# A change to a kernel

A Trainium2 kernel in raw Bass. Each change is traced through the code before it is run; then its result is given, and at the end why.

## The inputs

The reference program's inputs, by name, type and shape:

~~~text
x: float32 [16, 64, 256]
ctx_2048: float32 [16, 64, 256]
L0_xattn_wq: float32 [256, 256]
L0_xattn_bq: float32 [256]
L0_xattn_wkv: float32 [512, 256]
L0_xattn_bkv: float32 [512]
L0_xattn_wp: float32 [256, 256]
L0_xattn_bp: float32 [256]
L0_ffn_gate_weight: float32 [8, 256]
L0_ffn_gate_w: float32 [8, 176, 256]
L0_ffn_up_w: float32 [8, 176, 256]
L0_ffn_down_w: float32 [8, 256, 176]
L0_ffn_sh_gate_w: float32 [352, 256]
L0_ffn_sh_up_w: float32 [352, 256]
L0_ffn_sh_down_w: float32 [256, 352]
L1_xattn_Wq: float32 [256, 2048]
L1_xattn_Wk: float32 [256, 2048]
L1_xattn_Wv: float32 [256, 2048]
L1_xattn_Wo: float32 [2048, 256]
L1_ffn_W: float32 [256, 256]
L1_ffn_b: float32 [256]
L1_ffn_lora_A: float32 [8, 16, 256]
L1_ffn_lora_B: float32 [8, 256, 16]
L1_ffn_gate_w: float32 [8, 256]
L1_ffn_gate_b: float32 [8]
L2_xattn_Wh: float32 [2, 128, 128]
L2_xattn_wg_w: float32 [256, 256]
L2_xattn_wo_w: float32 [256, 256]
L2_xattn_gn_gamma: float32 [256]
L2_xattn_gn_beta: float32 [256]
L2_ffn_Wg: float32 [256, 8]
L2_ffn_W1: float32 [8, 256, 704]
L2_ffn_W3: float32 [8, 256, 704]
L2_ffn_W2: float32 [8, 704, 256]
L3_ffn_W_q: float32 [256, 128]
L3_ffn_keys: float32 [2, 64, 64]
L3_ffn_down_embed: float32 [512, 256]
L3_ffn_up_embed: float32 [512, 256]
L3_ffn_gate_w: float32 [256, 1024]
L3_ffn_up_w: float32 [256, 1024]
L3_ffn_down_w: float32 [1024, 256]
~~~

## The kernel

This version passes the check below. Parts that the changes do not touch are left out, as marked.

~~~python
import itertools
from contextlib import ExitStack, contextmanager
import concourse.bass as bass
import numpy as np
from concourse import mybir
F32 = mybir.dt.float32
I32 = mybir.dt.int32
U32 = mybir.dt.uint32
ALU = mybir.AluOpType
ACT = mybir.ActivationFunctionType
AX = mybir.AxisListType
P = 128
T = 1024
D = 256
KB = D // P
NT = T // P
SEQ = 64
SEQS = T // SEQ
LOADED = 16
# ... lines 20 to 23 left out
EXPERTS = 8
TILES = 2 * T // P + EXPERTS - 1
# ... lines 26 to 29 left out
class Chain:
    def __init__(self, eng, sem, passed):
        self.eng, self.sem, self.passed, self.base, self.n = eng, sem, passed, 0, 0
    def step(self, ins):
        ins.then_inc(self.sem, 1)
        self.n += 1
        self.eng.wait_ge(self.sem, self.base + self.n)
    def mark(self, ins):
        ins.then_inc(self.sem, 1)
        self.n += 1
    def wait(self):
        self.eng.wait_ge(self.sem, self.base + self.n)
# ... lines 42 to 53 left out
        self.base, self.n = start + trips * per, 0
class Core:
    def __init__(self, nc, ctx, dram):
        self.nc, self.ctx, self.dram = nc, ctx, dram
# ... lines 58 to 60 left out
    def sb(self, name, shape, dt=F32):
        return self.ctx.enter_context(self.nc.sbuf_tensor(name, shape, dt))
# ... lines 63 to 79 left out
    def take(self, *dims, dt=F32, rows=P):
        n = int(np.prod(dims))
        assert self.at + n <= self.width, (self.at, n, self.width)
        ap = self.buf[0:rows, self.at:self.at + n]
        self.at += n
        if dt != F32:
            ap = ap.bitcast(dt)
        if len(dims) > 1:
            names = "abcde"[:len(dims)]
            ap = ap.rearrange(f"p ({' '.join(names)}) -> p {' '.join(names)}",
                              **{c: d for c, d in zip(names[1:], dims[1:])})
        return ap
def bc(ap, axis, n):
    shape = list(ap.shape)
    return ap.unsqueeze(axis).broadcast_to(shape[:axis] + [n] + shape[axis:])
def shared(nc, ctx, dram):
    k = Core(nc, ctx, dram)
    k.X = k.sb("X", [P, NT, D])
    k.CTXT = k.sb("CTXT", [P, KB, T])
    k.XNT = k.sb("XNT", [P, KB, T])
    k.xs = [k.sb(f"xs{p}", [P, D]) for p in (0, 1)]
    k.xT = [k.sb(f"xT{p}", [P, KB, P]) for p in (0, 1)]
    k.st = [k.sb(f"st{p}", [P, 6]) for p in (0, 1)]
    k.mv = [k.sb(f"mv{p}", [P, 2]) for p in (0, 1)]
    k.ve = [k.sb(f"ve{p}", [P, 1]) for p in (0, 1)]
    k.rstd = [k.sb(f"rstd{p}", [P, 1]) for p in (0, 1)]
    k.ident = k.sb("ident", [P, P])
    k.ones = k.sb("ones", [P, P])
    k.tri = k.sb("tri", [P, P])
# ... lines 109 to 115 stand in the diff
    k.strip1 = k.sb("strip1", [P, 4])
    k.col8 = k.sb("col8", [P, 4, 32])
    k.strips = k.sb("strips", [P, 2, 4, 4])
    k.strip_ok = k.sem("strip_ok")
    k.bank = k.ctx.enter_context(nc.psum_tensor("bank", [P, 8, 512], F32))
    k.big = k.sb("big", [P, 38200])
    k.arena_buf, k.early, k.late = k.big[:, 0:16200], k.big[:, 16200:29400], k.big[:, 29400:38200]
    k.sh_g, k.sh_u, k.sh_d = k.sb("shared_g", [P, KB, 352]), k.sb("shared_u", [P, KB, 352]), k.sb("shared_d", [P, 3, D])
    k.gates = k.sb("gates", [P, 2, KB, EXPERTS])
    k.bias0 = k.sb("bias0", [P, D + 4])
    k.moe, k.moe_at = None, None
    k.x_tile = k.sem("x_tile")
# ... lines 128 to 139 left out
def constants(k):
    def pool(e):
        e.memset(k.ident[:, :], 0.0).then_inc(k.const, 1)
        e.memset(k.ones[:, :], 1.0).then_inc(k.const, 1)
        e.memset(k.tri[:, :], 1.0).then_inc(k.const, 1)
# ... lines 145 to 151 stand in the diff
        e.iota(k.slot_no[:, :], pattern=[[1, TILES]], base=0, channel_multiplier=0,
               allow_small_or_imprecise_dtypes=True).then_inc(k.const, 1)
        e.wait_ge(k.const, 9)
        e.affine_select(out=k.ident[:, :], in_=k.ident[:, :], compare_op=ALU.not_equal, fill=1.0,
                        base=0, pattern=[[-1, P]], channel_multiplier=1).then_inc(k.const, 1)
        e.affine_select(out=k.tri[:, :], in_=k.tri[:, :], compare_op=ALU.is_ge, fill=0.0,
                        base=-1, pattern=[[1, P]], channel_multiplier=-1).then_inc(k.const, 1)
        e.affine_select(out=k.lower[:, :, :], in_=k.lower[:, :, :], compare_op=ALU.is_ge, fill=0.0,
                        base=-1, pattern=[[1, EXPERTS], [-1, EXPERTS]], channel_multiplier=0)\
# ... lines 161 to 166 left out
        e.affine_select(out=k.strips[:, 0], in_=k.strips[:, 0], compare_op=ALU.is_ge, fill=0.0, base=0,
                        pattern=[[-32, 4], [-8, 4]], channel_multiplier=1)
        e.affine_select(out=k.strips[:, 1], in_=k.strips[:, 1], compare_op=ALU.not_equal, fill=1.0, base=0,
                        pattern=[[-32, 4], [-1, 4]], channel_multiplier=1)
        e.affine_select(out=k.col8[:, :, :], in_=k.col8[:, :, :], compare_op=ALU.is_ge, fill=0.0, base=0,
                        pattern=[[-8, 4], [1, 32]], channel_multiplier=0).then_inc(k.strip_ok, 1)
        e.wait_ge(k.strip_ok, 2)
        e.affine_select(out=k.strips[:, 0], in_=k.strips[:, 0], compare_op=ALU.is_ge, fill=0.0, base=7,
                        pattern=[[32, 4], [8, 4]], channel_multiplier=-1)
        e.affine_select(out=k.col8[:, :, :], in_=k.col8[:, :, :], compare_op=ALU.is_ge, fill=0.0, base=7,
                        pattern=[[8, 4], [-1, 32]], channel_multiplier=0).then_inc(k.strip_ok, 1)
# ... lines 178 to 189 left out
    return dict(pool=pool, pe=pe, act=act, dve=dve)
# ... lines 191 to 211 left out
def ln_tiles_dve(e, k, ch, at0, free=None, then=None):
# ... lines 213 to 238 left out
    ch.step(e.tensor_reduce(am, src, AX.X, ALU.max, apply_absolute_value=True))
# ... lines 240 to 249 left out
def attention_qdq(k, l):
    H, HD = 16, 16
    HP, RG, R = H // 2, 4, 32
    at0 = 8 * l
    done0 = LOADED + 8 * l
    A = Arena(k.arena_buf, 16200)
    W = Arena(k.early, 3472)
# ... lines 257 to 268 left out
    mx, ri = [A.take(H) for _ in (0, 1)], [A.take(H) for _ in (0, 1)]
# ... lines 270 to 273 left out
    S = {n: k.sem("a0_" + n) for n in per_tile + ("wq_ld", "wk_ld", "wp_ld", "w_dq", "w_ps", "w_sb", "hd", "p_sb",
                                                 "pt_ps", "pt_sb")}
# ... lines 276 to 281 left out
    def sp(e):
        e.dma_start(wn[0], g["wq"]).then_inc(S["wq_ld"], 16)
        e.dma_start(bqk, g["bqk"]).then_inc(S["wk_ld"], 16)
        e.dma_start(wk, g["wkT"]).then_inc(S["wk_ld"], 16)
        e.dma_start(k.CTXT[:, :, :], g["ctxT"]).then_inc(k.ctx_ld, 16)
        e.dma_start(wv, g["wvT"]).then_inc(S["wk_ld"], 16)
        for dst, src in ((wn[1], g["wp"]), (bv, g["bv"]),
                         (bp, g["bp"].partition_broadcast(P))):
            e.dma_start(dst, src).then_inc(S["wp_ld"], 16)
    def pool(e):
# ... lines 292 to 297 left out
        e.affine_select(out=head, in_=head, compare_op=ALU.is_ge, fill=0.0, base=0,
                        pattern=[[-HD, RG * 2]], channel_multiplier=1).then_inc(k.masks, 1)
        e.wait_ge(k.masks, masks0 + 4)
        e.affine_select(out=head, in_=head, compare_op=ALU.is_ge, fill=0.0, base=HD - 1,
                        pattern=[[HD, RG * 2]], channel_multiplier=-1).then_inc(k.masks, 1)
# ... lines 303 to 306 left out
        for p in (0, 1):
            e.affine_select(out=ones[p], in_=ones[p], compare_op=ALU.is_ge, fill=0.0, base=0,
                            pattern=[[0, H], [-SEQ, 2]], channel_multiplier=1).then_inc(k.masks, 1)
        e.wait_ge(k.masks, masks0 + 9)
        for p in (0, 1):
            e.affine_select(out=ones[p], in_=ones[p], compare_op=ALU.is_ge, fill=0.0, base=SEQ - 1,
                            pattern=[[0, H], [SEQ, 2]], channel_multiplier=-1).then_inc(k.masks, 1)
# ... lines 314 to 334 left out
    def dve(e):
        ch = k.chain(e, "dve")
# ... lines 337 to 343 left out
        def maxima(t):
# ... lines 345 to 349 left out
            e.tensor_tensor(pr[p], s, bc(m, 3, SEQ), ALU.subtract).then_inc(S["d_sb"], 1)
# ... lines 351 to 358 left out
        def result(t):
            e.wait_ge(S["y_ps"], t + 1)
            e.wait_ge(S["x_pre"], t + 1)
            e.tensor_tensor(k.X[:, t, :], k.X[:, t, :], k.bank[:, V, D:2 * D], ALU.add).then_inc(k.x_tile, 1)
# ... lines 363 to 371 left out
        e.tensor_tensor(bkm, bc(odd, 1, KB), bc(bqk[:, 2:4], 2, 2), ALU.mult).then_inc(S["hd"], 1)
        normalise(1)
        e.wait_ge(k.x_tile, done0)
# ... lines 375 to 456 left out
    def pe(e):
# ... lines 458 to 485 left out
        def values(t):
            if t >= 3:
                e.wait_ge(k.x_tile, done0 + t - 2)
# ... lines 489 to 534 left out
        def result(t):
# ... lines 536 to 539 left out
            mm(e, bank[:, V, D:2 * D], [(oT[t % 2][:, kb], wT[1][:, kb]) for kb in range(KB)]).then_inc(S["y_ps"], 1)
# ... lines 541 to 570 left out
    return dict(sp=sp, pool=pool, dve=dve, act=act, pe=pe)
def rank_dve(e, ch, k, mask, s, n, ra, rb):
# ... lines 573 to 575 left out
    ch.mark(e.tensor_tensor(a, bc(s, 2, n), bc(s, 3, n), ALU.is_gt))
    ch.step(e.tensor_tensor(b, bc(s, 2, n), bc(s, 3, n), ALU.is_equal))
    ch.step(e.tensor_tensor(b, b, bc(k.lower[:, 0:n, 0:n], 1, groups), ALU.mult))
    ch.step(e.tensor_tensor(a, a, b, ALU.add))
    ch.step(e.tensor_reduce(mask, a, AX.X, ALU.add))
    ch.step(e.tensor_scalar(mask, mask, 2.0, None, ALU.is_lt))
# ... lines 582 to 588 stand in the diff
    NB = -(-F // row)
    FP = NB * row
    RING, YS = 4, 2
    LAG = 1 if shared_expert else 0
    WGU, WD = KB * 2 * F, NB * D
    STRIDE = WGU + WD
# ... lines 595 to 601 stand in the diff
    A = Arena(k.big[:, low:3384], 3384 - low)
    hot = A.take(2, NT, P)
    slot = A.take(2, NT, TILES)
    LG, EX, W8, MK, PRE, CN = [A.take(NT, E) for _ in range(6)]
    DM = LG
    mxr, smr, rir, sumd = [A.take(NT) for _ in range(4)]
    pos, pt, pr = [A.take(2, NT) for _ in range(3)]
# ... lines 609 to 611 left out
    eidf = A.take(TILES)
    run, invT = [hot[:, 1, 3 + n].rearrange("p (t e) -> p t e", e=E) for n in range(4)], hot[:, 1, 7]
    ra, rb = hot[:, 0, 0:4].rearrange("p t m -> p (t m)"), hot[:, 0, 4:8].rearrange("p t m -> p (t m)")
    eq = hot[:, 1, 0:3].rearrange("p t m -> p (t m)")[:, 0:TILES * E].rearrange("p (s e) -> p s e", e=E)
    A = Arena(k.big[:, low:3384], 3384 - low)
    h1, hh, hT = A.take(F), A.take(FP), A.take(NB, P)
    xgT = [A.take(KB, P) for _ in (0, 1)]
    ys = [A.take(D) for _ in range(YS)]
    if shared_expert:
        A = Arena(k.big[:, 3384:16200], 16200 - 3384)
        XN = A.take(NT, D)
        ring = A.take(2 * RING, D)
        hT = [hT, A.take(NB, P)]
        FS, FB = 352, (128, 128, 96)
        sg, sh = [A.take(512) for _ in (0, 1)], A.take(2, len(FB), 512)
        shg, shu, shd = k.sh_g, k.sh_u, k.sh_d
    else:
# ... lines 629 to 645 stand in the diff
    k.moe_at = {n: start[n] + ends[n] for n in MOE_SEMS}
    TURN, LOGIT, COUNT, INV = 0, 2 + 2 * LAG, 2 + 2 * LAG, 3 + 2 * LAG
    if shared_expert:
        GU, HT, Y, XT = (4, 5), (6, 7), (0, 1), (2, 3)
# ... lines 650 to 652 left out
    def after(e, name, n):
        e.wait_ge(S[name], start[name] + n)
    def tell(ins, name, n=1):
        return ins.then_inc(S[name], n)
    def sp(e):
        if shared_expert:
            for dst, src in ((gw, g[prefix + "_gate"]), (shg[:, :, :], g["sh_g"]), (shu[:, :, :], g["sh_u"]),
                             (shd[:, 0:2], g["sh_d"][0:256].rearrange("(b p) d -> p b d", p=P)),
                             (shd[0:96, 2], g["sh_d"][256:352])):
                tell(e.dma_start(dst, src), "gate_ld", 16)
        else:
            tell(e.dma_start(gw, g[prefix + "_gate"]), "gate_ld", 16)
        order = [(x, 0) for x in range(E)] if shared_expert else \
            [(x, d) for d, group in ((2, (3, 4)), (3, (1, 2, 5)), (5, (0, 6, 7))) for x in group]
        for x, d in order:
            if d:
                e.wait_ge(k.x_tile, LOADED + 8 * min(d, l))
            w = WB[:, x * STRIDE:(x + 1) * STRIDE]
            tell(e.dma_start(w[:, 0:WGU], g[prefix + "_gu"][x].rearrange("p k f -> p (k f)")), "wts", 16)
            tell(e.dma_start(w[0:row, WGU:STRIDE].rearrange("p (b d) -> p b d", d=D),
# ... lines 673 to 679 stand in the diff
        if shared_expert:
            for n in range(6):
# ... lines 682 to 702 stand in the diff
            ln_stats_dve(e, k, ch, t, t)
        for n in range(4):
            ch.mark(e.memset(run[n][:, 0:NT], 0.0))
            ch.mark(e.memset(sums[n][:, 0:E], 0.0))
        for t in range(NT):
            p = t % 2
            e.wait_ge(k.ln_rstd, at0 + t + 1)
            e.tensor_scalar(XN[:, t], k.X[:, t, :], k.mv[p][:, 0:1], k.rstd[p][:, 0:1], ALU.subtract, ALU.mult)\
# ... lines 711 to 714 left out
        after(e, "lg_ps", NT)
        ch.step(e.tensor_reduce(mxr, lg, AX.X, ALU.max))
        tell(e.tensor_tensor(LG, lg, bc(mxr, 2, E), ALU.subtract), "mx")
        after(e, "ex", 1)
        ch.step(e.tensor_reduce(smr, EX, AX.X, ALU.add))
        ch.step(e.reciprocal(rir, smr))
        ch.step(e.tensor_tensor(EX, EX, bc(rir, 2, E), ALU.mult))
# ... lines 722 to 727 left out
        tell(e.tensor_tensor(W8, EX, MK, ALU.mult), "mk")
        after(e, "mk", 1)
        if not shared_expert:
            ch.step(e.tensor_reduce(smr, W8, AX.X, ALU.add))
            ch.step(e.reciprocal(rir, smr))
            ch.step(e.tensor_tensor(W8, W8, bc(rir, 2, E), ALU.mult))
        after(e, "cnt", 1)
        ch.mark(e.tensor_copy(PRE, k.bank[:, COUNT, 0:NT * E].rearrange("p (t e) -> p t e", e=E)))
# ... lines 736 to 741 left out
        for n, d in enumerate((1, 2, 4)):
            if n == 0:
                ch.mark(e.tensor_tensor(PRE, PRE, OFF, ALU.add))
            ch.step(e.tensor_tensor(sums[n + 1][:, E:2 * E], sums[n][:, E:2 * E], sums[n][:, E - d:2 * E - d], ALU.add))
        bend, before_it = sums[3][:, E:2 * E], sums[3][:, E - 1:2 * E - 1]
        ch.step(e.tensor_scalar(bx, before_it, float(P), 1.0, ALU.mult, ALU.add))
        ch.step(e.tensor_tensor(PRE, PRE, bc(bx, 1, NT), ALU.add))
        ch.step(e.tensor_tensor(DM, PRE, MK, ALU.mult))
# ... lines 750 to 761 stand in the diff
        tell(e.tensor_copy(invT[0:TILES], k.bank[0:TILES, INV, 0:P]), "inv_sb")
        after(e, "inv_t", 1)
        tell(e.tensor_copy(inv, k.bank[:, INV, P:P + TILES]), "inv")
        for d, w in ((pos[:, 0], wA), (pos[:, 1], wB)):
            ch.step(e.tensor_tensor(CN, DM, bc(d, 2, E), ALU.is_equal))
            ch.step(e.tensor_tensor(CN, CN, W8, ALU.mult))
            ch.step(e.tensor_reduce(w, CN, AX.X, ALU.add))
        ch.step(e.tensor_tensor(eq, bc(bend, 1, TILES), bc(k.slot_no[:, :], 2, E), ALU.is_le))
        ch.step(e.tensor_reduce(eidf, eq, AX.X, ALU.add))
        tell(e.tensor_scalar(eid, eidf, E - 1.0, float(STRIDE), ALU.min, ALU.mult), "eid")
# ... lines 772 to 774 left out
        if shared_expert:
            for t in range(NT):
                after(e, "shy_ps", t + 1)
                tell(e.tensor_tensor(k.X[:, t, :], k.X[:, t, :], k.bank[:, SHY[t % 2], 0:D], ALU.add), "shy")
        def product(s):
# ... lines 780 to 788 left out
            tell(ins, "h_sb")
        def turned(s):
            after(e, "ht_ps", s + 1)
            tell(e.tensor_copy(hT[s % 2][:, 4:NB], k.bank[:, HT[0] + 1, 0:(NB - 4) * P]
                               .rearrange("p (b m) -> p b m", m=P)), "ht_dve")
        def result(s):
            after(e, "y_ps", s + 1)
            if s >= YS:
                after(e, f"y_st{s % YS}", 16 * (s // YS))
            tell(e.tensor_copy(ys[s % YS], k.bank[:, Y[s % 2], 0:D]), "y_sb")
        for s in range(TILES):
            product(s)
            if s >= 1 + LAG:
                result(s - 1 - LAG)
            if NB > 4:
                turned(s)
# ... lines 805 to 814 stand in the diff
            e.wait_ge(k.xt_ps, at0 + t + 1 + CREDIT)
            dst = k.XNT[:, :, t * P:(t + 1) * P] if shared_expert else k.xT[t % 2][:, :, :]
            if not shared_expert and t >= 2:
                after(e, "lg_ps", t - 1)
            e.copy(dst, k.bank[:, TURN + t % 2, 0:D].rearrange("p (k m) -> p k m", k=KB)).then_inc(k.xt_sb, 1)
        def shared(n):
            after(e, "sh_ps", n + 1)
            if n >= 2:
                after(e, "sh_h", n - 1)
            m, b = FB[n % 3], SHB[n % 2]
            tell(e.activation(sg[n % 2][0:m], k.bank[0:m, b, :], ACT.Silu), "sh_s")
            tell(e.copy(sh[0:m, n // 3, n % 3], k.bank[0:m, b + 1, :]), "sh_u")
        after(e, "mx", 1)
        tell(e.activation(EX, LG, ACT.Exp), "ex")
        if shared_expert:
            for n in range(6):
                shared(n)
        def rows(s):
# ... lines 833 to 835 left out
            tell(e.copy(xgT[s % 2], k.bank[:, XT[s % 2], 0:D].rearrange("p (k m) -> p k m", k=KB)), "xgt_sb")
        def gate(s):
# ... lines 838 to 840 left out
            src = k.bank[:, GU[s % 2], 0:F] if shared_expert else k.bank[:, 0:NC, 0:chunk]
            dst = h1 if shared_expert else h1.rearrange("p (n c) -> p n c", n=NC)
            tell(e.activation(dst, src, ACT.Silu), "hs")
        def turned(s):
            after(e, "ht_ps", s + 1)
            if s >= 1 + LAG:
                after(e, "y_ps", s - LAG)
# ... lines 848 to 856 stand in the diff
            if s < TILES:
                gate(s)
            if s + 1 < TILES and not LAG:
                rows(s + 1)
            if s >= LAG:
# ... lines 862 to 871 stand in the diff
            if n >= 2 and b == 0:
                after(e, "sh_u", n - 1)
            w, c = (shg, shu)[b], n % 3
            ins = mm(e, bank[0:FB[c], SHB[n % 2] + b, :],
                     [(w[:, kb, c * P:c * P + FB[c]], k.XNT[:, kb, n // 3 * 512:(n // 3 + 1) * 512]) for kb in range(KB)])
            if b == 1:
                tell(ins, "sh_ps")
        def shared_down(t):
            if t == 0:
                after(e, "sh_h", 3)
            if t == 4:
                after(e, "sh_h", 6)
            if t >= 2:
                after(e, "shy", t - 1)
            tell(mm(e, bank[:, SHY[t % 2], 0:D],
                    [(sh[0:n, t // 4, b, t % 4 * P:(t % 4 + 1) * P], shd[0:n, b]) for b, n in enumerate(FB)]), "shy_ps")
# ... lines 888 to 964 left out
        def down(s):
            after(e, "ht_act", s + 1)
            if NB > 4:
                after(e, "ht_dve", s + 1)
            if s >= 1 + LAG:
                after(e, "y_sb", s - LAG)
            for b in range(NB):
                ins = e.matmul(bank[:, Y[s % 2], 0:D], hT[s % 2][0:row, b, :],
                               WB[0:row, bass.ds(at[s] + (WGU + b * D), D)], start=b == 0, stop=b == NB - 1)
            tell(ins, "y_ps")
        place(0)
        turn(0)
        for s in range(TILES + 1 + LAG):
            if s < TILES:
                gate_up(s)
            if LAG and 1 <= s <= TILES:
                turn_h(s - 1)
            if not LAG and s >= 1:
                down(s - 1)
            if s + 1 < TILES:
                turn(s + 1)
            if not LAG and s < TILES:
# ... lines 987 to 993 stand in the diff
    FIRST = 4
    at0, done0 = 8 * l, LOADED + 8 * l
    A = Arena(k.arena_buf, 16200)
    W, W2 = Arena(k.late, 2048), Arena(k.late[:, 6900:8800], 1900)
    w3 = [a.take(3, KB, HD) for a in (W, W, W2, W2)]
    wo = [W.take(D) for _ in (0, 1)]
    qT = [A.take(T) for _ in (0, 1)]
# ... lines 1001 to 1003 left out
    cT = A.take(T)
    mx, sm, ri = A.take(NT), A.take(NT), A.take(NT)
    assert A.at <= 8000
    A = Arena(k.big[:, 8000:16200], 8200)
    kT = [A.take(T) for _ in range(FIRST)]
    v = [A.take(NT, HD) for _ in range(FIRST)]
    S = {n: k.sem("a2_" + n) for n in
         ("w0", "w1", "w2", "w3", "o0", "o1", "f_ps", "f_sb", "s_ps", "d_sb", "p_sb", "pb", "qk_ps", "qk_sb", "v_ps", "v_sb", "pt_ps",
          "pt_act", "pt_dve", "wo_ps", "wo_sb", "c_ps", "c_sb")}
    wsem, osem = [S["w0"], S["w1"], S["w2"], S["w3"]], [S["o0"], S["o1"]]
    g = k.dram
    masks0 = k.count_masks(1)
# ... lines 1016 to 1041 stand in the diff
            ln_rstd_pool(e, k, at0 + t, t % 2)
    def dve(e):
        ch = k.chain(e, "dve")
        e.sem_inc(S["wo_sb"], 2)
# ... lines 1046 to 1052 left out
        def v_copy(h):
            if h < FIRST:
                return
            e.wait_ge(S["v_ps"], h - FIRST + 1)
            e.tensor_copy(v[h % FIRST], k.bank[:, VB:VB + 2, :].rearrange("p b (t d) -> p (b t) d", d=HD))\
                .then_inc(S["v_sb"], 1)
        def softmax(h):
# ... lines 1060 to 1062 left out
            e.tensor_tensor(s_sb, s, bc(mx, 2, SEQ), ALU.subtract).then_inc(S["d_sb"], 1)
# ... lines 1064 to 1067 left out
            e.tensor_tensor(pb[64:128, :, 1], s_sb[64:128], bc(ri[64:128], 2, SEQ), ALU.mult).then_inc(S["pb"], 1)
# ... lines 1069 to 1086 left out
        for j in range(4):
            e.wait_ge(S["wo_ps"], (H - 1) * 4 + (j + 1))
            for t in (2 * j, 2 * j + 1):
                e.tensor_tensor(k.X[:, t], k.X[:, t], k.bank[:, QK0 + j % 2, (t % 2) * D:(t % 2 + 1) * D],
                                ALU.add).then_inc(k.x_tile, 1)
    def act_first(e):
# ... lines 1093 to 1132 left out
    def pe_first(e):
        for h in range(FIRST):
            e.wait_ge(wsem[h], 16)
# ... lines 1136 to 1146 left out
    def pe(e):
# ... lines 1148 to 1151 left out
        e.wait_ge(S["f_sb"], 2 * FIRST)
        def project(h):
            e.wait_ge(wsem[h % FIRST], 16 * (h // FIRST + 1))
# ... lines 1155 to 1176 left out
        def out_proj(h, last=False):
            e.wait_ge(osem[h % 2], 16 * (h // 2 + 1))
            e.wait_ge(S["c_sb"], h + 1)
            for j in range(4):
                if last and j >= 2:
                    e.wait_ge(k.x_tile, done0 + 2 * (j - 1))
# ... lines 1183 to 1189 left out
        def pv(h):
            e.wait_ge(S["pt_act"], h + 1)
            e.wait_ge(S["pt_dve"], h + 1)
            for t in range(NT):
                ins = e.matmul(bank[:, CB + t // 4, (t % 4) * P:(t % 4 + 1) * P], v[h % FIRST][:, t], pT[:, t],
# ... lines 1195 to 1197 left out
        for h in range(H):
            scores(h)
            if h + 1 < H:
# ... lines 1201 to 1203 left out
                if h + 1 >= FIRST:
                    e.wait_ge(S["v_sb"], h + 2 - FIRST)
            turn_p(h)
            if h > 0:
                e.wait_ge(S["qk_sb"], qk_at(min(h + 2, H)) + 2)
# ... lines 1209 to 1215 stand in the diff
    def at(self, i, p, name):
        return i * (2 * len(self.names)) + (2 * self.names.index(name) + p + 1)
    def done(self, ins):
        ins.then_inc(self.sem, 1)
# ... lines 1220 to 1223 left out
def lora_mixture(k, l):
    E, R = EXPERTS, 16
    at0, done0 = 8 * l, LOADED + 8 * l
    A = Arena(k.big[:, 0:3500], 3500)
    W = Arena(k.late[:, 2100:4100], 2000)
    ga = W.take(KB, E + E * R)
# ... lines 1230 to 1239 left out
    S = {n: k.sem("l3_" + n) for n in ("ld", "xa_ps", "xa_sb", "shift", "exp", "xw", "at_ps", "at_sb", "y_ps", "x_pre")}
    g = k.dram
    TURN, XAB = 4, 6
    def sp(e):
        for dst, src in ((ga, g["l3_ga"]), (wt, g["l3_w"]), (lb, g["l3_b"]),
                         (bias, g["l3_bias"].partition_broadcast(P)), (gb, g["l3_gb"].partition_broadcast(P))):
            e.dma_start(dst, src).then_inc(S["ld"], 16)
# ... lines 1247 to 1255 left out
    def dve(e):
        ch = k.chain(e, "dve")
# ... lines 1258 to 1267 left out
        e.tensor_tensor(EX, LG, bc(top, 2, E), ALU.subtract).then_inc(S["shift"], 1)
# ... lines 1269 to 1274 left out
        for t in range(0, NT, 2):
            xa = XA[:, t:t + 2, E:E + E * R].rearrange("p t (e r) -> p t e r", r=R)
            e.tensor_tensor(xa, xa, bc(EX[:, t:t + 2], 3, R), ALU.mult).then_inc(S["xw"], 1)
        for t in range(NT):
            e.wait_ge(S["x_pre"], t + 1)
            e.wait_ge(S["y_ps"], t // 2 * 2 + 2)
            e.tensor_tensor(k.X[:, t, :], k.X[:, t, :], k.bank[:, t // 2, (t % 2) * D:(t % 2 + 1) * D], ALU.add)\
                .then_inc(k.x_tile, 1)
    def act(e):
# ... lines 1284 to 1299 left out
        for t in range(NT):
            e.wait_ge(S["at_ps"], t + 1)
            if t >= 2:
                e.wait_ge(S["y_ps"], t - 1)
            e.copy(xaT[t % 2], k.bank[:, TURN + t % 2, 0:P]).then_inc(S["at_sb"], 1)
    def pe(e):
# ... lines 1306 to 1331 left out
        def low_rank(t):
            e.wait_ge(S["at_sb"], t + 1)
            e.matmul(bank[:, t // 2, (t % 2) * D:(t % 2 + 1) * D], xaT[t % 2], lb, start=False, stop=True,
                     skip_group_check=True).then_inc(S["y_ps"], 1)
# ... lines 1336 to 1349 left out
    return dict(sp=sp, pool=pool, dve=dve, act=act, pe=pe)
def retention_buffers(k):
    W = Arena(k.late[:, 4100:6900], 2800)
    H, HD = 2, 128
# ... lines 1354 to 1359 left out
def retention(k, l):
    H, HD = 2, 128
    at0, done0 = 8 * l, LOADED + 8 * l
    r4 = k.ret
    wh, wg, wo, gam, bet, dn = [r4[n] for n in ("wh", "wg", "wo", "gam", "bet", "dn")]
# ... lines 1365 to 1373 left out
    S = {n: k.sem("r4_" + n) for n in ("q_ps", "q_sb", "wr", "wg", "s_ps", "abd", "o_ps", "var", "root", "yn", "yt_ps",
                                       "yt_sb", "y_ps")}
# ... lines 1376 to 1379 left out
    def sp(e):
        for dst, src in ((wh, g["r4_wh"]), (wg, g["r4_wg"]), (wo, g["r4_wo"]), (dn, g["r4_decay"]),
                         (gam, g["r4_gamma"].partition_broadcast(P)), (bet, g["r4_beta"].partition_broadcast(P))):
            e.dma_start(dst, src).then_inc(r4["ld"], 16)
# ... lines 1384 to 1399 left out
    def dve(e):
        ch = k.chain(e, "dve")
# ... lines 1402 to 1429 left out
        def add(t):
            e.wait_ge(S["y_ps"], t + 1)
            e.tensor_tensor(k.X[:, t, :], k.X[:, t, :], k.bank[:, Y + t % 2, 0:D], ALU.add).then_inc(k.x_tile, 1)
# ... lines 1433 to 1441 left out
    def act(e):
# ... lines 1443 to 1456 left out
        for t in range(NT):
            e.wait_ge(S["yt_ps"], t + 1)
            if t >= 2:
                e.wait_ge(S["y_ps"], t - 1)
            e.copy(yT[t % 2], k.bank[:, TURN + t % 2, 0:D].rearrange("p (k m) -> p k m", k=KB)).then_inc(S["yt_sb"], 1)
    def pe(e):
# ... lines 1463 to 1495 left out
        def project(t):
            e.wait_ge(S["yt_sb"], t + 1)
            if t >= 2:
                e.wait_ge(k.x_tile, done0 + t - 1)
            mm(e, bank[:, Y + t % 2, 0:D], [(yT[t % 2][:, kb], wo[:, kb]) for kb in range(KB)]).then_inc(S["y_ps"], 1)
# ... lines 1501 to 1522 left out
    return dict(sp=sp, pool=pool, dve=dve, act=act, pe=pe)
def decay_masks(heads, n):
    gam = np.float32(1.0) - np.float32(2.0) ** (np.float32(-5.0) - np.arange(heads, dtype=np.float32))
    idx = np.arange(n, dtype=np.float32)
# ... lines 1527 to 1530 left out
def feature_attention(k, l):
    G = 8
    J = 4
    R = 32
    RG = P // R
# ... lines 1536 to 1543 left out
    at0, done0 = 8 * l, LOADED + 8 * l
# ... lines 1545 to 1556 left out
    names = ("ld", "cm", "xm", "cv", "s_ps", "mx", "nt_ps", "nm", "t_ps", "ex", "v_ps", "vs", "o_ps", "od", "v_sb")
    S, start = k.again(names)
    def after(e, name, n):
        e.wait_ge(S[name], start[name] + n)
    def halves(u):
# ... lines 1562 to 1568 stand in the diff
    def pool(e):
        def keys(t):
            if t >= 2:
                after(e, "s_ps", STEPS * UNITS * (t - 1))
            e.tensor_tensor(cm[t % 2], bc(cr[:, t], 1, J), bc(k.strip8[:, :], 2, D), ALU.mult).then_inc(S["cm"], 1)
        def queries(t):
# ... lines 1575 to 1577 left out
            e.tensor_tensor(xm[t % 2], bc(k.xs[t % 2][:, :], 1, J), bc(k.strip8[:, :], 2, D), ALU.mult)\
# ... lines 1579 to 1609 left out
    def dve(e):
        ch = k.chain(e, "dve")
# ... lines 1612 to 1616 left out
        def top(u, r):
# ... lines 1618 to 1622 left out
            e.tensor_reduce(nm[t % 2][:, b, r * R + 2 * jp:r * R + 2 * jp + 2],
                            k.bank[:, SBK + step % SBN, :].rearrange("p (j n) -> p j n", j=2), AX.X, ALU.max,
                            negate=True).then_inc(S["mx"], 1)
# ... lines 1626 to 1629 left out
        def final(t):
            after(e, "v_sb", t + 1)
            e.tensor_tensor(k.X[:, t, :], k.X[:, t, :], tmp, ALU.add).then_inc(k.x_tile, 1)
# ... lines 1633 to 1655 left out
    def act(e):
# ... lines 1657 to 1662 left out
        def exps(u):
            for n, pair in enumerate((B_, A_)):
# ... lines 1665 to 1668 left out
                e.activation(pt[u % 2][:, r].rearrange("p r j n -> p r (j n)"), k.bank[:, r, :], ACT.Exp,
                             scale=float(G) ** -0.5).then_inc(S["ex"], 1)
# ... lines 1671 to 1692 left out
    def pe(e):
# ... lines 1694 to 1780 left out
            if u % UNITS == 1 and t > 0:
                sort(t - 1)
            if u > 0:
                values(u - 1, 1)
# ... lines 1785 to 1791 stand in the diff
    RD, HALF = 64, T // 2
    IB, EB, UB = I // P, NE // P, 4
    MINE, SETS = 4, (0, 2, 6)
    at0, done0 = 8 * l, LOADED + 8 * l
    A, A2 = Arena(k.arena_buf, 16200), Arena(k.late, 8800)
    W = Arena(k.early, 13200)
# ... lines 1798 to 1802 left out
    qT = A.take(T)
# ... lines 1804 to 1808 left out
    iota, eight = W.take(NE), W.take(TOP)
    m0, m1, m8, ex = [W.take(NT, TOP) for _ in range(4)]
# ... lines 1811 to 1819 left out
    S = {n: k.sem("p7_" + n) for n in names}
# ... lines 1821 to 1825 left out
    def sp(e):
        e.wait_ge(k.x_tile, LOADED + 8 * min(l, 6))
        for dst, src in ((wq, g["p7_q"]), (keys, g["p7_keys"]), (wgu, g["p7_gu"]), (de, g["p7_de"]),
                         (ue, g["p7_ue"]), (dn, g["p7_dn"])):
            e.dma_start(dst, src).then_inc(S["ld"], 16)
        e.wait_ge(k.x_tile, LOADED + 8 * l)
        e.dma_start(g["xd"].rearrange("(t p) d -> p t d", p=P), k.X[:, :, :]).then_inc(S["xd"], 16)
        e.wait_ge(S["xd"], 16)
        e.dma_start(XP.rearrange("p (j h) d -> p j h d", h=2), g["xd"].rearrange("(j p h) d -> p j h d", p=P, h=2))\
            .then_inc(S["xp"], 16)
        for u in range(NT):
            e.wait_ge(k.x_tile, done0 + u + 1)
            e.dma_start(rows(u // 2, u % 2), XP[:, u]).then_inc(S["st"], 16)
        e.wait_ge(S["st"], 16 * NT)
# ... lines 1840 to 1853 left out
    def dve(e):
        ch = k.chain(e, "dve")
# ... lines 1856 to 1874 left out
        def both(b):
# ... lines 1876 to 1882 left out
            e.tensor_tensor(ex[:, r], m8[:, r], bc(m8[:, r, 0], 2, TOP), ALU.subtract).then_inc(S["top"], 1)
# ... lines 1884 to 1886 left out
        def places(b):
# ... lines 1888 to 1902 left out
            e.tensor_tensor(w8[:, r], ex[:, r], bc(ri[:, r], 2, TOP), ALU.mult).then_inc(S["ix"], 1)
# ... lines 1904 to 1922 left out
        def add(u):
# ... lines 1924 to 1926 left out
            e.tensor_tensor(XP[:, u], XP[:, u], k.bank[:, OUT + u % 2, 0:D], ALU.add).then_inc(k.x_tile, 1)
# ... lines 1928 to 1976 left out
    def act(e):
# ... lines 1978 to 1990 left out
        def exp(b):
            r = slice(UB * b, UB * b + UB)
            e.wait_ge(S["top"], b + 1)
            e.activation(ex[:, r], ex[:, r], ACT.Exp).then_inc(S["exp"], 1)
        def hot(n, pair):
            for m in range(n, n + pair):
# ... lines 1997 to 2003 left out
                e.activation(away[m % 2], iota, ACT.Abs, bias=nix[:, u, c:c + 1]).then_inc(S["near"], 1)
# ... lines 2005 to 2049 left out
    def pe(e):
# ... lines 2051 to 2088 left out
        def down(u):
            if u == 0:
                e.wait_ge(S["e_sb"], 2 * EB)
            if u >= 2:
                e.wait_ge(k.x_tile, done0 + u - 1)
# ... lines 2094 to 2138 left out
    return dict(sp=sp, pool=pool, dve=dve, act=act, pe=pe, stores=True)
# ... lines 2140 to 2149 left out
def later_layers(a, rows, cols):
# ... lines 2151 to 2175 left out
    gu = np.stack([a["L3_ffn_gate_w"].reshape(D, 2, 512), a["L3_ffn_up_w"].reshape(D, 2, 512)], axis=2)
    g["p7_gu"] = gu.reshape(KB, P, 4, 512).transpose(1, 0, 2, 3)
    g["p7_de"], g["p7_ue"], g["p7_dn"] = rows(a["L3_ffn_down_embed"].T), rows(a["L3_ffn_up_embed"]), rows(a["L3_ffn_down_w"])
# ... lines 2179 to 2181 left out
    ind = np.tile(np.eye(4, dtype=np.float32), (8, 1)).reshape(8, 4, 4)
    ind = np.concatenate([ind[0:1], np.zeros((7, 4, 4), np.float32)]).reshape(32, 4)
    ind = np.repeat(np.tile(ind, (4, 1))[:, :, None], P, axis=2)
    g["f6_tables"] = np.concatenate([sel.reshape(4, P, P).transpose(1, 0, 2), ind], axis=1)
# ... lines 2186 to 2193 stand in the diff
        out_st = k.sem("out_st")
        block = ctx.enter_context(nc.Block())
        def run(e, who):
# ... lines 2197 to 2202 stand in the diff
                    s[who](e)
        @block.sync
        def _(e):
            xr = dram["x"].rearrange("(t p) d -> p t d", p=P)
            e.dma_start(k.X[:, 0:2, :], xr[:, 0:2]).then_inc(k.x_first, 16)
            e.dma_start(k.X[:, 2:NT, :], xr[:, 2:NT]).then_inc(k.x_tile, 16)
            run(e, "sp")
            if "stores" in stages[-1]:
                return
            e.wait_ge(k.x_tile, LOADED + 8 * (len(stages) - 1))
# ... lines 2213 to 2243 left out
def kernel(**inputs):
# ... lines 2245 to 2248 left out
    arrays, dram = {}, {}
    for name, v in laid_out(a).items():
        arrays[name] = np.ascontiguousarray(v)
        dram[name] = nc.dram_tensor(name, v.shape, mybir.dt.from_np(v.dtype), kind="ExternalInput").ap()
# ... lines 2253 to 2256 left out
~~~

## The check

Each version is built for the chip and then run in the instruction-level simulator with its race detector on. The run must end, and the outputs must be finite and agree with the reference within bounds. A version can fail by a data race, a semaphore race, a deadlock, NaN or inf, wrong values, a read of memory that it has not written, or a refusal by the build. The simulator fills memory that was never written with NaN and refuses most reads of bytes that still belong to an earlier tile. The race detector takes semaphore waits and drains, with what follows from them, as order. Queue order serves between TensorE's matmuls and transposes, except in the row-tile case below; on another engine it does not order a compute instruction's write after an earlier compute instruction's read, whatever the distance. It also counts as data races, when nothing orders them, two engines on one PSUM bank and 32-partition quadrant, reads included; two matmuls from different row tiles of one tiling mode into one bank and quadrant; and two Pool instructions in which different Q7 cores both read or both write the same 16 partitions, the cores being counted from each operand's start partition. A wait on an engine's compute instruction covers its earlier compute instructions. Most reads of SBUF or PSUM bytes last written under another tensor's name are refused, padding included.

## Change 1, to the kernel above

~~~diff
--- before.py
+++ after.py
@@ -109,7 +109,7 @@
     k.lower = k.sb("lower", [P, EXPERTS, EXPERTS])
     k.slot_no = k.sb("slot_no", [P, TILES])
     k.row_no = k.sb("row_no", [P, P])
-    k.token_no = k.sb("token_no", [P, NT])
+    k.token_no = k.sb("token_no", [P, 2, NT])
     k.zeros = k.sb("zeros", [P, P])
     k.half = k.sb("half", [P, 1])
     k.strip8 = k.sb("strip8", [P, 4])
@@ -145,7 +145,7 @@
         e.memset(k.lower[:, :, :], 1.0).then_inc(k.const, 1)
         e.iota(k.row_no[:, :], pattern=[[1, P]], base=1, channel_multiplier=0,
                allow_small_or_imprecise_dtypes=True).then_inc(k.const, 1)
-        e.iota(k.token_no[:, :], pattern=[[P, NT]], base=0, channel_multiplier=1,
+        e.iota(k.token_no[:, :, :], pattern=[[T, 2], [P, NT]], base=P, channel_multiplier=1,
                allow_small_or_imprecise_dtypes=True).then_inc(k.const, 1)
         e.memset(k.half[:, :], -0.5).then_inc(k.const, 1)
         e.memset(k.zeros[:, :], 0.0).then_inc(k.const, 1)
@@ -582,7 +582,7 @@
 RANK_STEPS = 6
 MOE_SEMS = ("gate_ld", "wts", "xn_st", "lg_ps", "mx", "ex", "mk", "cnt", "hot", "inv_ps", "inv_sb", "inv_t", "inv", "eid",
             "xg0", "xg1", "xg2", "xg3", "xgt_ps", "xgt_sb", "gu_ps", "hs", "h_sb", "ht_ps", "ht_act", "ht_dve",
-            "y_ps", "y_sb", "y_st0", "y_st1", "ga0", "ga1", "sh_ps", "sh_s", "sh_u", "sh_h", "shy_ps", "shy")
+            "y_ps", "y_sb", "y_st0", "y_st1", "ga0", "ga1", "ga2", "ga3", "sh_ps", "sh_s", "sh_u", "sh_h", "shy_ps", "shy")
 def experts(k, l, F, chunk, row, base, shared_expert, prefix):
     E = EXPERTS
     NC = F // chunk
@@ -595,7 +595,7 @@
     at0, done0 = 8 * l, LOADED + 8 * l
     WB = k.big[:, base:base + E * STRIDE]
     U = Arena(k.big[:, 0:3384], 3384)
-    idx, inv = U.take(2, NT, dt=I32), U.take(TILES, dt=I32)
+    inv = U.take(TILES, dt=I32)
     eid = U.take(TILES, dt=I32)
     wA, wB = U.take(NT), U.take(NT)
     low = U.at
@@ -629,17 +629,19 @@
         XN = k.XNT.ap().rearrange("p k t -> p (k t)").rearrange("p (u d) -> p u d", d=D)
         ring = XN
         hT = [hT, hT]
-    xg, ya = ring[:, 0:RING], ring[:, RING:2 * RING]
+    xg, ya = ring[:, 0:RING], ring.rearrange("p (n q) d -> p n q d", q=2)
     gw = k.gates[:, shared_expert * 1]
     g = k.dram
     xn_d, yg_d = g["xn"], g["yg"]
+    to_xn = xn_d[P:].rearrange("(c t p) d -> t p c d", p=P, t=NT)
+    from_yg = yg_d[P:].rearrange("(c t p) d -> t p c d", p=P, t=NT)
     if k.moe_at is None:
         S = {n: k.sem("m_" + n) for n in MOE_SEMS}
         k.moe, k.moe_at = S, {n: 0 for n in MOE_SEMS}
     S, start = k.moe, dict(k.moe_at)
-    ends = dict(gate_ld=16 * (1 + 4 * shared_expert), wts=16 * 2 * E, xn_st=16 * NT, lg_ps=NT, mx=1, ex=1, mk=1, cnt=1,
+    ends = dict(gate_ld=16 * (1 + 4 * shared_expert), wts=16 * 2 * E, xn_st=16 * (NT + 1), lg_ps=NT, mx=1, ex=1, mk=1, cnt=1,
                 hot=2, inv_ps=1, inv_sb=1, inv_t=1, inv=1, eid=1, xgt_ps=TILES, xgt_sb=TILES, gu_ps=TILES, hs=TILES, h_sb=TILES,
-                ht_ps=TILES, ht_act=TILES, ht_dve=TILES * (NB > 4), y_ps=TILES, y_sb=TILES, ga0=16 * NT, ga1=16 * NT,
+                ht_ps=TILES, ht_act=TILES, ht_dve=TILES * (NB > 4), y_ps=TILES, y_sb=TILES, ga0=32, ga1=32, ga2=32, ga3=32,
                 sh_ps=6, sh_s=6, sh_u=6, sh_h=6, shy_ps=NT, shy=NT)
     ends.update({f"xg{q}": 16 * len(range(q, TILES, RING)) for q in range(RING)})
     ends.update({f"y_st{q}": 16 * len(range(q, TILES, YS)) for q in range(YS)})
@@ -673,7 +675,16 @@
                              g[prefix + "_d"][x].rearrange("(b p) d -> p b d", p=row)), "wts", 16)
         for t in range(NT):
             e.wait_ge(k.ln_out, at0 + t + 1)
-            tell(e.dma_start(xn_d[t * P:(t + 1) * P, :], XN[:, t]), "xn_st", 16)
+            tell(e.dma_start(to_xn[t], bc(XN[:, t], 1, 2)), "xn_st", 16)
+            if t == 0:
+                tell(e.dma_start(xn_d[0:P], XN[:, 0]), "xn_st", 16)
+    def sp_last(e):
+        for q in range(YS):
+            after(e, f"y_st{q}", ends[f"y_st{q}"])
+        for t in range(NT):
+            if t >= 4:
+                e.wait_ge(k.x_tile, done0 + t - 3)
+            tell(e.dma_start(ya[:, t % 4], from_yg[t]), f"ga{t % 4}", 16)
     def pool(e):
         for t in range(NT):
             ln_rstd_pool(e, k, at0 + t, t % 2)
@@ -682,21 +693,25 @@
                 after(e, "sh_u", n + 1)
                 both = sh[0:FB[n % 3], n // 3, n % 3]
                 tell(e.tensor_tensor(both, both, sg[n % 2][0:FB[n % 3]], ALU.mult), "sh_h")
-        after(e, "inv", 1)
-        after(e, "xn_st", 16 * NT)
-        for s in range(TILES):
+        def fetch(s):
             if s >= RING:
                 after(e, "xgt_ps", s - RING + 1)
             tell(e.indirect_dma_start(xg[:, s % RING], None, xn_d, bass.IndirectOffsetOnAxis(ap=inv[:, s:s + 1], axis=0)),
                  f"xg{s % RING}", 16)
-        for q in range(YS):
-            after(e, f"y_st{q}", ends[f"y_st{q}"])
-        for t in range(NT):
-            if t >= 2:
-                e.wait_ge(k.x_tile, done0 + t - 1)
-            for q in (0, 1):
-                tell(e.indirect_dma_start(ya[:, 2 * (t % 2) + q], None, yg_d,
-                                          bass.IndirectOffsetOnAxis(ap=idx[:, q, t:t + 1], axis=0)), f"ga{t % 2}", 16)
+        def deliver(s):
+            after(e, "y_sb", s + 1)
+            if s >= 1:
+                after(e, f"y_st{(s - 1) % YS}", 16 * ((s - 1) // YS + 1))
+            tell(e.indirect_dma_start(yg_d, bass.IndirectOffsetOnAxis(ap=inv[:, s:s + 1], axis=0), ys[s % YS], None),
+                 f"y_st{s % YS}", 16)
+        after(e, "inv", 1)
+        after(e, "xn_st", 16 * (NT + 1))
+        for s in range(RING):
+            fetch(s)
+        for s in range(TILES):
+            if s + RING < TILES:
+                fetch(s + RING)
+            deliver(s)
     def dve(e):
         ch = k.chain(e, "dve")
         for t in (0, 1):
@@ -750,12 +765,11 @@
         ch.mark(e.tensor_reduce(pos[:, 0], DM, AX.X, ALU.max))
         ch.step(e.tensor_reduce(sumd, DM, AX.X, ALU.add))
         ch.step(e.tensor_tensor(pos[:, 1], sumd, pos[:, 0], ALU.subtract))
-        ch.mark(e.tensor_scalar(idx, pos, -1.0, None, ALU.add))
         ch.step(e.tensor_scalar(pt, pos, 1.0 / P, -0.5 - 0.5 / P, ALU.mult, ALU.add))
         ch.step(e.tensor_scalar(pt, pt, ROUND, ROUND, ALU.add, ALU.subtract))
         ch.mark(e.scalar_tensor_tensor(pr, pt, -float(P), pos, ALU.mult, ALU.add))
         ch.step(e.tensor_tensor(slot, bc(pt, 3, TILES), bc(bc(k.slot_no[:, :], 1, NT), 1, 2), ALU.is_equal))
-        ch.step(e.tensor_tensor(slot, slot, bc(bc(k.token_no[:, :], 2, TILES), 1, 2), ALU.mult))
+        ch.step(e.tensor_tensor(slot, slot, bc(k.token_no[:, :, :], 3, TILES), ALU.mult))
         for q in (0, 1):
             tell(e.tensor_tensor(hot[:, q], bc(pr[:, q], 2, P), bc(k.row_no[:, :], 1, NT), ALU.is_equal), "hot")
         after(e, "inv_ps", 1)
@@ -805,10 +819,9 @@
         for s in range(TILES - 1 - LAG, TILES):
             result(s)
         for t in range(NT):
-            p = t % 2
-            after(e, f"ga{p}", 32 * (t // 2 + 1))
-            ch.step(e.scalar_tensor_tensor(k.X[:, t], ya[:, 2 * p], wA[:, t:t + 1], k.X[:, t], ALU.mult, ALU.add))
-            e.scalar_tensor_tensor(k.X[:, t], ya[:, 2 * p + 1], wB[:, t:t + 1], k.X[:, t], ALU.mult, ALU.add)\
+            after(e, f"ga{t % 4}", 16 * (t // 4 + 1))
+            ch.step(e.scalar_tensor_tensor(k.X[:, t], ya[:, t % 4, 0], wA[:, t:t + 1], k.X[:, t], ALU.mult, ALU.add))
+            e.scalar_tensor_tensor(k.X[:, t], ya[:, t % 4, 1], wB[:, t:t + 1], k.X[:, t], ALU.mult, ALU.add)\
                 .then_inc(k.x_tile, 1)
     def act(e):
         for t in range(NT):
@@ -848,9 +861,6 @@
             n = min(NB, 4)
             tell(e.copy(hT[s % 2][0:row, 0:n], k.bank[0:row, HT[s % 2], 0:n * P].rearrange("p (b m) -> p b m", m=P)),
                  "ht_act")
-        def store(s):
-            after(e, "y_sb", s + 1)
-            tell(e.dma_start(yg_d[s * P:(s + 1) * P, :], ys[s % YS]), f"y_st{s % YS}", 16)
         after(e, "eid", 1)
         rows(0)
         for s in range(TILES + LAG):
@@ -862,10 +872,6 @@
                 turned(s - LAG)
             if s + 1 < TILES and LAG:
                 rows(s + 1)
-            if s >= 1 + LAG:
-                store(s - 1 - LAG)
-        for s in range(TILES - 1, TILES):
-            store(s)
     def pe(e):
         bank = k.bank
         def share(n, b):
@@ -987,7 +993,7 @@
                 turn_h(s)
             if LAG and s >= 2:
                 down(s - 2)
-    return dict(sp=sp, pool=pool, dve=dve, act=act, pe=pe)
+    return dict(sp=sp, sp_last=sp_last, pool=pool, dve=dve, act=act, pe=pe)
 def attention_wide(k, l):
     H, HD = 16, 128
     HALF = T // 2
@@ -1016,26 +1022,27 @@
     QK0, VB, TB, CB, SB_ = 0, 2, 2, 4, 6
     def qk_at(h):
         return 4 * h - 2 * min(h, FIRST)
+    def load(e, h):
+        e.dma_start(w3[h % FIRST], g["a2_qkv"][h:h + 1].rearrange("h p c k f -> p (h c) k f"))\
+            .then_inc(wsem[h % FIRST], 16)
+    def load_o(e, h):
+        e.dma_start(wo[h % 2], g["a2_o"][h:h + 1].rearrange("h p d -> p (h d)")).then_inc(osem[h % 2], 16)
+    def sp_first(e):
+        for h in range(FIRST):
+            load(e, h)
+        load_o(e, 0)
+        load_o(e, 1)
     def sp(e):
-        def load(h):
-            e.dma_start(w3[h % FIRST], g["a2_qkv"][h:h + 1].rearrange("h p c k f -> p (h c) k f"))\
-                .then_inc(wsem[h % FIRST], 16)
-        def load_o(h):
-            e.dma_start(wo[h % 2], g["a2_o"][h:h + 1].rearrange("h p d -> p (h d)")).then_inc(osem[h % 2], 16)
-        for h in range(FIRST):
-            load(h)
-        load_o(0)
-        load_o(1)
         for h in range(H):
             if h + FIRST < H:
                 if h < FIRST:
                     e.wait_ge(S["qk_ps"], qk_at(h + 1))
                 else:
                     e.wait_ge(S["v_ps"], h - FIRST + 1)
-                load(h + FIRST)
+                load(e, h + FIRST)
             if 1 <= h < H - 1:
                 e.wait_ge(S["wo_ps"], 4 * h)
-                load_o(h + 1)
+                load_o(e, h + 1)
     def pool(e):
         e.memset(pb, 0.0).then_inc(k.masks, 1)
         for t in range(NT):
@@ -1209,7 +1216,7 @@
                 out_proj(h - 1)
             pv(h)
         out_proj(H - 1, last=True)
-    return dict(sp=sp, pool=pool, dve=dve, act=act, pe=pe, pe_first=pe_first, act_first=act_first)
+    return dict(sp=sp, sp_first=sp_first, pool=pool, dve=dve, act=act, pe=pe, pe_first=pe_first, act_first=act_first)
 class Stages:
     def __init__(self, sem, *names):
         self.sem, self.names = sem, names
@@ -1562,7 +1569,7 @@
         return u // UNITS, u % UNITS // 2, u % 2
     def strips(pair):
         return (0, 1) if pair == A_ else (2, 3)
-    def sp(e):
+    def sp_first(e):
         e.wait_ge(k.moe["y_ps"], k.moe_at["y_ps"] - TILES + NT)
         e.dma_start(cr, k.dram["ctx"].rearrange("(t p) d -> p t d", p=P)).then_inc(S["ld"], 16)
         e.dma_start(tables, k.dram["f6_tables"]).then_inc(S["ld"], 16)
@@ -1785,7 +1792,7 @@
         values(NU - 1, 0)
         values(NU - 1, 1)
         sort(NT - 1)
-    return dict(sp=sp, pool=pool, dve=dve, act=act, pe=pe)
+    return dict(sp_first=sp_first, pool=pool, dve=dve, act=act, pe=pe)
 def peer_mlp(k, l):
     I = 1024
     K, TOP, NE = PEER_KEYS, PEER_TOP, PEER_EXPERTS
@@ -2186,8 +2193,8 @@
     return g
 def program(nc, dram, out, which=range(LAYERS)):
     with ExitStack() as ctx:
-        dram = dict(dram, xn=nc.dram_tensor("xn", (T, D), F32, kind="Internal").ap(),
-                    yg=nc.dram_tensor("yg", (TILES * P, D), F32, kind="Internal").ap(),
+        dram = dict(dram, xn=nc.dram_tensor("xn", (2 * T + P, D), F32, kind="Internal").ap(),
+                    yg=nc.dram_tensor("yg", (2 * T + P, D), F32, kind="Internal").ap(),
                     xd=nc.dram_tensor("xd", (T, D), F32, kind="Internal").ap(), out=out)
         k = shared(nc, ctx, dram)
         stages = [constants(k)] + [MAKERS[l](k, n) for n, l in enumerate(which)]
@@ -2197,6 +2204,8 @@
             for n, s in enumerate(stages):
                 if who + "_first" in s:
                     s[who + "_first"](e)
+                if n > 0 and who + "_last" in stages[n - 1]:
+                    stages[n - 1][who + "_last"](e)
                 if n > 1 and who != "sp":
                     e.wait_ge(k.x_tile, LOADED + 8 * (n - 1))
                 if who in s:
~~~

### Trace

1. Hunks in order.
 - `token_no` grows from `[P, NT]` to `[P, 2, NT]`; its iota gets base `P` and an outer step `T`.
 - `MOE_SEMS` gains `ga2`, `ga3`.
 - `idx` leaves the arena `U`.
 - `ya` becomes a view of all of `ring`; views `to_xn` and `from_yg` are added.
 - `ends` changes for `xn_st` and `ga0`..`ga3`.
 - SP stores each `XN` tile twice, plus rows 0..127 of `xn`; `sp_last` reads `yg` back.
 - Pool: `fetch` and a scatter, `deliver`, interleave; the final gathers go.
 - DVE: the `idx` op goes, the `slot` multiply changes, the final loop reads `ya[:, t % 4, q]`.
 - ACT loses `store`.
 - `attention_wide` and `feature_attention` move loads to `sp_first`.
 - `xn` and `yg` become `(2T+P, D)`; `run` calls `_last` of stage n-1 after `_first` of stage n.

2. Index values. The iota gives 128 + 1024q + 128t + p: minimum 128, maximum 128+1024+896+127 = 2175, inside 2176 rows. `bc(k.token_no[:, :, :], 3, TILES)` has shape [P,2,8,23], equal to `slot`. A used row of a tile receives the one value of its (q, token); a padding row receives 0. The values are integers far below 2^24, so VectorE's fp32 arithmetic holds them. The matmul lines for `inv_ps` are left out; its operands are taken from F32 arenas.

3. Do the stores put token rows where those values point? `xn_d[P:]` split as `(c t p)` puts c, t, p at row 128 + 1024c + 128t + p, the same formula. `bc(XN[:, t], 1, 2)` is [P,2,256], like `to_xn[t]`. The step-0 dimension is on the source only, and the Trainium skill's DMA page lets a source repeat. Padding reads row 0, written by `xn_d[0:P]` from `XN[:, 0]`: finite. The count is 8 + 1 DMAs, and Pool waits `16 * (NT + 1)`, the full total, so no partial count is trusted.

4. Scatter. `deliver(s)` sends `ys[s % YS]` by `inv[:, s:s + 1]`; the operand order (out, out offset, in, in offset) fits the call. Do repeated indices spoil results? Padding rows all go to row 0; the DMA page says that one of the duplicates lands. `from_yg` begins at row `P`, so row 0 is never consumed. Each of the 2048 rows from 128 is named once, since each token has two chosen experts and q separates them. No consumed row stays unwritten. Between DMAs row 0 could race, but `after(e, f"y_st{(s - 1) % YS}", 16 * ((s - 1) // YS + 1))` finishes tile s-1 first: s=1 waits y_st0 at 16, s=2 waits y_st1 at 16, s=22 waits y_st1 at 176.

5. Can Pool's interleave stall? It fetches 0..3. At s=0, `fetch(4)` needs xgt_ps 1, then `deliver(0)` needs y_sb 1. With LAG=1, PE reaches `down(0)` in trip 2 after `turn(3)`, whose data is prefetched. In general `down(s)` follows `turn(s+3)`, while `fetch(s+4)` precedes `deliver(s)`. With LAG=0, `down(s)` is in trip s+1, needing less. DVE `result(s)` waits for the store of s-2: `result(2)` needs y_st0 at 16, from `deliver(0)`. At s=19..22 there is no fetch. The circle does not close.

6. Read-back. `sp_last` waits y_st0 = 12·16 and y_st1 = 11·16, the completion of all stores. For t ≥ 4 it waits `done0 + t - 3`: t=4 waits done0+1, the x_tile of t=0, the last reader of slot 0; t=7 waits done0+4. DVE waits `ga{t % 4}` at 16 for t=0..3 and 32 for t=4..7, matching `ends`. One DMA at a time is in flight per `ga` semaphore. Slot 0 of `ya` is c=0, hence q=0 and `pos[:, 0]`, multiplied by `wA`; slot 1 takes `wB`. The weights agree.

7. `ya[:, 0]` and `ya[:, 1]` now lie over `xg` slots 0..3. Is their last reader finished? The final y_st follows Pool's y_sb 23, which follows `down(22)`, and PE's last turn of `xg` came before that. In the non-shared layer ring slots 4..7 also held `XN`; Pool waited for every xn_st before its first fetch. Ordered through semaphores on both counts.

8. Lifetime of `inv`. It now serves until the last `deliver`, at columns 0..22 of `big`. The second arena starts at `low` = 23+23+8+8 = 62, past it. The arena of `attention_wide` starts at 0 too, but its ordinary writers wait for x_tile, which follows all y_st. The printed early loads of `attention_wide` go to `k.late`, and `kT` starts at 8000.

9. SP order. For layer 2: experts' `sp`, then `sp_first` (six loads without waits, as these were before), then `sp_last`, then the loop in `sp`. For layer 6, `sp_first` waits for y_ps of tile 8, which depends on Pool, PE, ACT and DVE, and only on SP work already issued. `k.moe_at` is read at emission, when layer 5's end stands. `if who in s` covers the missing `sp` in feature attention. Experts are not the last stage of the full kernel, as peer's `stores=True` shows, so both `sp_last` calls occur. No deadlock arises.

10. ACT no longer waits y_sb, so `act_first` may begin sooner and write `kT` over bytes of `sg` or `sh`. The printed names `f_ps` and `f_sb` suggest that it copies after PE's first projections; a wait on those covers earlier PE work, `down(22)` included. PE's own waits on h_sb, ht_act and xgt_sb drain banks 2..7 before then. Banks 0 and 1 may still be read by DVE's `result`. The bank choice and waits in lines 1093-1132 and 1136-1146 are left out, so this remains a small open risk rather than a finding.

11. Remaining places. The DVE chain counts its own marks, so removing `idx` shifts nothing; `slot` is still built behind steps. `MOE_SEMS` goes from 38 to 40 and `ends` has both new names. SBUF grows by 32 bytes per partition. Reuse of `xn` and `yg` in layer 5 follows layer 1's x_tile. The scatter and fetches run on GpSimd, which the skill requires for indirect DMA; SP's DMAs cast nothing.

12. Weighing: no printed line fails. The riskiest new access is SP's write of `ya` over `xg` together with its read of `yg`; the loop `after(e, f"y_st{q}", ends[f"y_st{q}"])` closes both. What remains is the lost y_sb wait on ACT before the unseen first-stage code, where a PSUM race would be the likeliest failure. The forecast is a pass.

Verdict before the run: it passes the check (chance of passing: 77 in 100).

### Result

The version passed the check. It also gave the right result on a Trainium2 chip.

## Why change 1 passed

A near version failed with a data race:

~~~text
RaceCondition: Single-core race (core 0)
WRITE(yg) without proper synchronization with prior op WRITE(yg) that updates m_y_st1 to 160, but this WRITE only waited on m_y_st1 >= 144. Both are SDMA packets (numbered per (queue, engine) ring, over the whole run, in the order their producers registered them): prior is packets on SWDGE queue 0 (qPoolDynamic) engines 13,14,15 (#42 on engine 0); current is packets on SWDGE queue 0 (qPoolDynamic) engines 0,1,2,3,4,5,6,7,8,9,10,11,12,13,14,15 (#43 on engine 0): the two DMAs spray these bytes over their engines differently (or the simulator does not know which engine moves which byte of one of  [cut]
[cut]
~~~

From that version to this one (the hunks that bear on the fault; 5 others are left out):

~~~diff
--- before.py
+++ after.py
@@ -701,4 +701,6 @@
         def deliver(s):
             after(e, "y_sb", s + 1)
+            if s >= 1:
+                after(e, f"y_st{(s - 1) % YS}", 16 * ((s - 1) // YS + 1))
             tell(e.indirect_dma_start(yg_d, bass.IndirectOffsetOnAxis(ap=inv[:, s:s + 1], axis=0), ys[s % YS], None),
                  f"y_st{s % YS}", 16)
~~~

The likeliest break is row 0 of `yg`. The scatter goes by `inv`, and padding rows carry index 0, so several tiles may write row 0. In `deliver`, `after(e, f"y_st{(s - 1) % YS}", 16 * ((s - 1) // YS + 1))` completes each scatter before the next.

The near version lacks that wait. The tenth `y_st1` increment, 160, belongs to tile 19. Its next scatter, tile 20, follows `y_sb` 21; through DVE's `result(19)` and `result(20)` that implies only `y_st1` 144 and `y_st0` 160, the stores of tiles 17 and 18. This matches the message's 144; packets #42 and #43 are adjacent. The shared bytes are likely row 0, since real rows are named once. Five other hunks between the two versions are not printed, so the padding row of the near version is taken to be that of this one.

The rule is in the DMA skill page: two DMAs on one queue are not ordered, only the completion semaphore orders them. Before the change, ACT stored each tile to its own rows `s * P`, so no overlap existed. The printed code never reads row 0 of `yg` back, since `from_yg` starts at `P`.

The trace in hindsight. Step 4 decided it: padding rows share row 0, and the wait on tile s-1 orders the scatters; its values 16, 16 and 176 recount correctly. Steps 6 and 7 also hold: 12 and 11 stores are awaited before `ya` is written.

Step 9 is loose: "y_ps of tile 8" is the eighth `y_ps`, which in the trace's numbering from 0 is `down(7)`. Its conclusion stands.

Step 10 rested on the left-out first-stage lines and the names `f_ps` and `f_sb`. The pass settles its doubt about banks 0 and 1 for the checker, and the chip run gave the right result. Step 2's `inv_ps` operands were left out too.

To carry over. When stores to distinct rows become indirect scatters with padding sent to one dummy row, check that each scatter waits for the previous scatter's full completion semaphore, even on the same queue.
